# A change to a kernel

A Trainium2 kernel in raw Bass. Each change is traced through the code before it is run; then its result is given, and at the end why.

## The inputs

From the reference program:

~~~python
kernel_name = 'mk_decoder_preln_d2_seqx_r4_0ae1ba'
~~~

The reference program's inputs, by name, type and shape:

~~~text
x: float32 [2, 1024, 256]
ctx_1024: float32 [2, 77, 256]
mask_BxS2_bf0: bool [2, 77]
L0_attn_norm_w: float32 [256]
L0_attn_W_in: float32 [1024, 256]
L0_attn_conv_w: float32 [512, 1, 4]
L0_attn_conv_b: float32 [512]
L0_attn_W_x: float32 [192, 512]
L0_attn_W_dt: float32 [512, 64]
L0_attn_b_dt: float32 [512]
L0_attn_A_log: float32 [512, 64]
L0_attn_Dp: float32 [512]
L0_attn_W_out: float32 [256, 512]
L0_xattn_W_q: float32 [256, 256]
L0_xattn_W_k: float32 [256, 256]
L0_xattn_W_v: float32 [256, 256]
L0_xattn_W_o: float32 [256, 256]
L0_ffn_ln1_w: float32 [256]
L0_ffn_ln1_b: float32 [256]
L0_ffn_ln2_w: float32 [256]
L0_ffn_ln2_b: float32 [256]
L0_ffn_conv_w: float32 [256, 1, 3]
L0_ffn_attn_w: float32 [256, 768]
L0_ffn_proj_w: float32 [256, 256]
L0_ffn_router_w: float32 [256, 4]
L0_ffn_expert_wv: float32 [4, 256, 2048]
L0_ffn_expert_proj: float32 [4, 1024, 256]
L1_attn_w_qkv: float32 [768, 256]
L1_attn_w_proj: float32 [256, 256]
L1_attn_b_proj: float32 [256]
L1_xattn_W: float32 [256, 256]
L1_xattn_b: float32 [256]
L1_ffn_W1: float32 [1024, 256]
L1_ffn_b1: float32 [1024]
L1_ffn_W2: float32 [256, 1024]
L1_ffn_b2: float32 [256]
~~~

## The kernel

This version passes the check below. Parts that the changes do not touch are left out, as marked.

~~~python
from contextlib import ExitStack
import concourse.bass as bass
from concourse import mybir
F32 = mybir.dt.float32
BF16 = mybir.dt.bfloat16
I32 = mybir.dt.int32
ALU = mybir.AluOpType
ACT = mybir.ActivationFunctionType
AX = mybir.AxisListType
P = 128
B, T, D = 2, 1024, 256
N = B * T
C = D // P
W = 512
NCH = N // W
CPB = T // W
DI, DS, DC, DR = 512, 64, 4, 64
CI = DI // P
PAIR = 2
DB = P // PAIR
G, NB = DS // PAIR, DI // DB
QT = W // P
# ... lines 23 to 25 left out
TAPS = 3
EPS = 1e-5
EPS_F32 = 1.1920929e-07
NEG = -1e30
LOG1P_LEAD = -0.0031760570127516985
LOG1P_REAL = -2.4194707507333337
LOG1P_PAIRS = ((-2.035754262762534, 1.2236674890945045), (0.15859421212759264, 2.891601343913589),
# ... lines 33 to 35 left out
        self.sem, self.base = sem, 0
    def at(self, k):
        return self.base + k
    def passed(self, k):
        self.base += k
# ... lines 41 to 46 left out
    def sig(self, name):
        if name not in self.signals:
            self.signals[name] = Signal(self.ctx.enter_context(self.nc.semaphore(name)))
        return self.signals[name]
# ... lines 51 to 62 left out
def norm(k, src, dst, centre=True, eps=EPS, weight=None, bias=None, loads=(), later=(), later_in=None, fills=()):
    nc, ps = k.nc, k.ps
    mean_ready, centred, squared = k.sig("mean_ready"), k.sig("centred"), k.sig("squared")
# ... lines 66 to 69 left out
    with ExitStack() as ctx:
        sq = k.sb("norm_sq", [P, NCH, C, W], ctx=ctx)
# ... lines 72 to 90 left out
        def _(pe):
# ... lines 92 to 97 left out
            for c in range(NCH):
                pe.wait_ge(squared.sem, squared.at(c + 1))
                for b in range(C):
                    mm = pe.matmul(ps[:, VAR + c, :], k.inv[:, :], sq[:, c, b, :], start=(b == 0), stop=(b == C - 1))
                mm.then_inc(var_ready.sem, 1)
        @block.vector
        def _(dve):
# ... lines 105 to 109 left out
            for c in range(NCH):
                dve.wait_ge(var_ready.sem, var_ready.at(c + 1))
                dve.wait_ge(root_squared.sem, root_squared.at(c + 1))
                dve.scalar_tensor_tensor(rstd[:, c, :], ps[:, VAR + c, :], float(eps), r0sq[:, c, :],
                                         ALU.add, ALU.mult).then_inc(newton.sem, 1)
                dve.wait_ge(newton.sem, newton.at(c + 1))
                dve.tensor_scalar(rstd[:, c, :], rstd[:, c, :], -0.5, 1.5, ALU.mult, ALU.add).then_inc(corrected.sem, 1)
# ... lines 117 to 123 left out
        def _(act):
            def affine_chunk(c):
# ... lines 126 to 129 left out
                for b in range(C):
                    x = dst[:, b, c * W:(c + 1) * W]
                    act.activation(x, x, ACT.Identity, scale=weight[:, b:b + 1],
                                   bias=bias[:, b:b + 1] if bias is not None else 0.0).then_inc(normed.sem, 1)
            for c in range(NCH):
                if centre:
                    act.wait_ge(centred.sem, centred.at(c + 1))
                act.activation(sq[:, c, :, :], chunk(body, c), ACT.Square).then_inc(squared.sem, 1)
            for c in range(NCH):
                act.wait_ge(var_ready.sem, var_ready.at(c + 1))
                act.activation(r0[:, c, :], ps[:, VAR + c, :], ACT.Abs_reciprocal_sqrt,
                               bias=k.eps[:, 0:1] if eps == EPS else k.eps[:, 1:2]).then_inc(root_ready.sem, 1)
# ... lines 142 to 147 left out
        def _(pool):
            for n, (to, value) in enumerate(fills):
                pool.memset(to, value).then_inc(filled.sem, 1)
                pool.wait_ge(filled.sem, filled.at(n + 1))
            for c in range(BY_POOL):
                pool.wait_ge(rstd_ready.sem, rstd_ready.at(c + 1))
                if not centre:
                    pool.wait_ge(squared.sem, squared.at(c + 1))
# ... lines 156 to 162 left out
    for s in (squared, var_ready, root_ready, root_squared, newton, corrected, rstd_ready):
# ... lines 164 to 171 left out
class Tile:
    def __init__(self, products, engine, take, rows=P, cols=W, then=None):
        self.products, self.engine, self.take, self.rows, self.cols = products, engine, take, rows, cols
# ... lines 175 to 177 left out
        self.fetch, self.normalise, self.tiles, self.needs = fetch, normalise, tiles, needs
        self.attended, self.pairs, self.fetches = attended, pairs, fetches
def project(k, tiles, banks=8, pending=None, beside=()):
# ... lines 181 to 183 left out
        tiles = tiles + pending.tiles
    summed = k.sig("summed")
    taken = {"act": k.sig("taken_act"), "dve": k.sig("taken_dve")}
# ... lines 187 to 192 left out
    with nc.Block() as block:
        @block.tensor
        def _(pe):
            for n, t in enumerate(tiles):
                if n >= banks:
                    old = tiles[n - banks]
                    pe.wait_ge(taken[old.engine].sem, taken[old.engine].at(count[n - banks]))
                if n >= own:
                    pe.wait_ge(pending.attended.sem, pending.attended.at(2 * pending.needs[n - own]))
                for i, (lhs, rhs) in enumerate(t.products):
                    mm = pe.matmul(ps[0:t.rows, n % banks, 0:t.cols], lhs, rhs, start=(i == 0),
                                   stop=(i == len(t.products) - 1))
                mm.then_inc(summed.sem, 1)
        def take_all(eng, name):
            for n, t in enumerate(tiles):
                if pending and name == "dve" and n == min(own, banks):
                    pending.normalise(eng)
                if t.engine == name:
                    eng.wait_ge(summed.sem, summed.at(n + 1))
                    t.take(eng, ps[0:t.rows, n % banks, 0:t.cols]).then_inc(taken[name].sem, 1)
                    if t.then:
                        eng.wait_ge(taken[name].sem, taken[name].at(count[n]))
# ... lines 215 to 219 left out
        def _(dve):
            for n, step in enumerate(beside):
                if n:
                    dve.wait_ge(went_by.sem, went_by.at(n))
                step(dve).then_inc(went_by.sem, 1)
# ... lines 225 to 229 left out
    summed.passed(len(tiles))
    went_by.passed(len(beside))
    followed.passed(sum(1 for t in tiles if t.then))
    for name in taken:
        taken[name].passed(done[name])
# ... lines 235 to 239 left out
def copy_to(dst, func=ACT.Copy, scale=1.0):
    return lambda eng, bank: eng.activation(dst, bank, func, scale=scale)
def dve_copy_to(dst):
    return lambda eng, bank: eng.tensor_copy(dst, bank)
def steps(k, name, ops):
    chain = k.sig(name)
    with k.nc.Block() as block:
        def run(eng, mine):
            for n, (who, call) in enumerate(ops):
# ... lines 249 to 263 left out
def add_into(k, x, y):
    added = k.sig("added")
    with k.nc.Block() as block:
        @block.vector
        def _(dve):
            dve.tensor_tensor(x[:, :, 0:N // 2], x[:, :, 0:N // 2], y[:, :, 0:N // 2], ALU.add)\
               .then_inc(added.sem, 1)
            dve.tensor_tensor(x[:, 0, N // 2:N], x[:, 0, N // 2:N], y[:, 0, N // 2:N], ALU.add)\
# ... lines 272 to 274 left out
        def _(pool):
            pool.tensor_tensor(x[:, 1, N // 2:N], x[:, 1, N // 2:N], y[:, 1, N // 2:N], ALU.add)\
                .then_inc(added.sem, 1)
    added.passed(3)
def mamba(k, a):
    X = k.X
    with ExitStack() as ctx:
        room = [k.sb(n, [P, QT, NB, PAIR, DB], ctx=ctx) for n in ("dbu_even", "dbu_odd")]
# ... lines 283 to 285 left out
        vec = k.sb("mamba_vec", [P, CI, DC + 3], ctx=ctx)
# ... lines 287 to 290 left out
        norm(k, X, XN, loads=weights + [(w_out[:], a["w_out"]), (vec[:], a["mamba_vec"]), (A[:], a["a_log"]),
# ... lines 292 to 294 left out
        for b in range(B):
            with ExitStack() as bctx:
                mamba_batch(k, b, a, room, flat, w, w_out, vec, A, diag, bctx)
def scan_weights(a, flat):
    sizes = (C * 2 * DI, CI * (DR + 2 * DS), DI)
    at = [sum(sizes[:n]) for n in range(4)]
# ... lines 301 to 304 left out
def mamba_batch(k, b, a, room, flat, w, w_out, vec, A, diag, ctx):
    X = k.X
    zs = k.sb("zs", [P, CI, T], ctx=ctx)
    du_t = k.sb("du_turned", [P, T // P, DI], ctx=ctx)
    b_t = k.sb("b_turned", [P, T // P, DS], ctx=ctx)
    near = k.sb("delta_near", [P, NB, W], ctx=ctx)
    if b == 0:
        xn = flat[0].rearrange("p (c n) -> p c n", c=C)[:, :, 0:T]
    else:
        xn = flat[0][:, 0:C * T].rearrange("p (c n) -> p c n", c=C)
    with ExitStack() as c2:
        scan_inputs(k, b, flat, xn, w, vec, A, diag, zs, du_t, b_t, near, room[0], c2)
    reload = []
    if b + 1 < B:
        reload = scan_weights(a, flat[1])[1]
        reload.append((flat[0][:, 0:C * T].rearrange("p (c n) -> p c n", c=C), k.xn_rows))
    with ExitStack() as c2:
        scan(k, b, A, room, du_t, b_t, near, diag, zs, reload, c2)
    tiles = []
    for h in range(CPB):
        for m in range(C):
            prods = [(w_out[:, c, m * P:(m + 1) * P], zs[:, c, h * W:(h + 1) * W]) for c in range(CI)]
            x = X[:, m, b * T + h * W:b * T + (h + 1) * W]
            tiles.append(Tile(prods, "dve", add_bank(x)))
    project(k, tiles)
def scan_inputs(k, b, flat, xn, w, vec, A, diag, zs, du_t, b_t, near, first_dbu, ctx):
# ... lines 331 to 337 stand in the diff
    whole = k.sb("c_whole", [DS, T], ctx=ctx)
    poly = k.sb("sp_poly", [P, CI, W], ctx=ctx)
    PAIRS, ROOM = len(LOG1P_PAIRS), 3
    square = k.sb("sp_square", [P, ROOM, CI, W], ctx=ctx)
    summed, taken, taken_dve = k.sig("summed"), k.sig("taken_act"), k.sig("taken_dve")
    tapped, convolved, u_ready = k.sig("tapped"), k.sig("convolved"), k.sig("u_ready")
# ... lines 344 to 359 stand in the diff
    takes = [t for t in order if not by_dve(t)]
    takes_dve = [t for t in order if by_dve(t)]
# ... lines 362 to 406 stand in the diff
            if b:
                pe.wait_ge(again.sem, again.at(16 * 4))
            for n, (kind, h, m) in enumerate(order):
                if n >= 8:
                    old = order[n - 8]
                    sem = taken_dve if by_dve(old) else taken
                    pe.wait_ge(sem.sem, sem.at(take_no[old]))
                cols = slice(h * W, (h + 1) * W)
                out = ps[:, n % 8, :]
                if kind in ("xm", "z"):
                    o = (m + (CI if kind == "z" else 0)) * P
                    for c in range(C):
                        mm = pe.matmul(out, w_in[:, c, o:o + P], xn[:, c, cols], start=(c == 0), stop=(c == C - 1))
                elif kind == "delta":
                    if m == 0:
                        pe.wait_ge(taken.sem, taken.at(take_no["low", h, 0]))
                    mm = pe.matmul(out, w_dt[:, m * P:(m + 1) * P], low[:, cols], start=True, stop=True)
                elif kind == "B":
                    for t in range(QT):
                        at = h * W + t * P
# ... lines 427 to 434 stand in the diff
                    o, rows = (DR + DS, DS) if kind == "C" else (0, P)
                    for c in range(CI):
                        if kind == "low":
                            pe.wait_ge(u_ready.sem, u_ready.at(h * CI + c + 1))
                        mm = pe.matmul(out[0:rows, :], w_x[:, c, o:o + rows], u[:, c, cols], start=(c == 0),
                                       stop=(c == CI - 1))
                mm.then_inc(summed.sem, 1)
        @block.scalar
        def _(act):
            def take(kind, h, m, dst, func, source=None, **kw):
                tile = (kind, h, m)
                act.wait_ge(summed.sem, summed.at(index[tile] + 1))
                act.activation(dst, bank(tile) if source is None else source, func, **kw).then_inc(taken.sem, 1)
            def take_xm(h):
                for m in range(CI):
                    take("xm", h, m, xm[:, m, DC - 1 + h * W:DC - 1 + (h + 1) * W], ACT.Copy)
            def take_z(h):
                for m in range(CI):
                    take("z", h, m, zs[:, m, h * W:(h + 1) * W], ACT.Silu)
            def take_low(h):
                take("low", h, 0, low[:, h * W:(h + 1) * W], ACT.Copy)
# ... lines 456 to 484 stand in the diff
                if b == 0:
                    act.wait_ge(xn_stored.sem, xn_stored.at(16))
                for t in range(QT):
                    take("du", 0, t, du_t[:, t, :], ACT.Copy)
                for t in range(QT):
                    act.wait_ge(taken.sem, taken.at(take_no["du", 0, t]))
                    for n in range(PAIR):
                        act.activation(first_dbu[:, t, :, n, :], du_t[:, t, :].rearrange("p (b d) -> p b d", d=DB),
                                       ACT.Copy, scale=b_t[:, t, n:n + 1]).then_inc(prefilled.sem, 1)
            if b == 0:
                act.activation(A[:], A[:], ACT.Exp).then_inc(a_ready.sem, 1)
            take_xm(0)
            take_xm(1)
# ... lines 498 to 514 stand in the diff
            def convolve(h):
                for m in range(CI):
                    x = u[:, m, h * W:(h + 1) * W]
                    dve.wait_ge(taken.sem, taken.at(take_no["xm", h, m]))
                    dve.tensor_scalar(x, xm[:, m, h * W:h * W + W], vec[:, m, 0:1], None, ALU.mult)\
                       .then_inc(tapped.sem, 1)
                    for j in range(1, DC):
                        dve.wait_ge(tapped.sem, tapped.at((h * CI + m) * (DC - 1) + j + 1))
                        dve.scalar_tensor_tensor(x, xm[:, m, h * W + j:h * W + j + W], vec[:, m, j:j + 1], x,
                                                 ALU.mult, ALU.add)\
                           .then_inc((tapped if j + 1 < DC else convolved).sem, 1)
            def take(tile, dst, rows=P):
                dve.wait_ge(summed.sem, summed.at(index[tile] + 1))
                dve.tensor_copy(dst, bank(tile)[0:rows, :]).then_inc(taken_dve.sem, 1)
            dve.memset(xm[:, :, 0:DC - 1], 0.0).then_inc(tapped.sem, 1)
            dve.wait_ge(tapped.sem, tapped.at(1))
            convolve(0)
# ... lines 532 to 538 stand in the diff
        def _(pool):
            if b == 0:
                for c in range(CI):
                    pool.tensor_scalar(diag[:, c, :], k.ident[:, :], vec[:, c, DC + 2:DC + 3], None, ALU.mult)\
# ... lines 543 to 550 stand in the diff
        def _(sp):
            if b == 0:
# ... lines 553 to 572 stand in the diff
            sp.wait_ge(c_stored.sem, c_stored.at(16 * CPB))
            sp.wait_ge(d_stored.sem, d_stored.at(16 * CPB))
            sp.wait_ge(d_near.sem, d_near.at(16 * PAIR))
    summed.passed(len(order))
    taken.passed(len(takes))
    taken_dve.passed(len(takes_dve))
# ... lines 579 to 589 stand in the diff
    prefilled.passed(QT * PAIR)
    if b == 0:
        xn_stored.passed(16)
        a_ready.passed(1)
        prepared.passed(CI + 1)
    else:
        again.passed(16 * 4)
def spread_delta(k, sp, b, h, to, here):
    rows = k.d_rows[b].rearrange("(b d) t -> d b t", d=DB)
    for n in range(PAIR):
        sp.dma_start(to[n * DB:(n + 1) * DB, :, :], rows[:, :, h * W:(h + 1) * W]).then_inc(here.sem, 16)
def scan(k, b, A, room, du_t, b_t, near, diag, zs, reload, ctx):
    nc, ps = k.nc, k.ps
    GB = 4
    LOOPS = G // GB
    UNITS, QUADS = GB * NB, GB * NB // 4
    SLICES = QT * PAIR
    MADE_AT = [sum(1 for n in range(SLICES) if max(0, n - 1) <= b) for b in range(NB)]
    RING = 4
    far = k.sb(f"delta_far{b}", [P, NB, W], ctx=ctx)
    hs = k.sb(f"hs{b}", [P, RING, 4, W], ctx=ctx)
    decays = k.sb(f"decays{b}", [P, RING, W], ctx=ctx)
# ... lines 612 to 616 left out
    weighed, summed, carried = k.sig("weighed"), k.sig("states_summed"), k.sig("carried")
# ... lines 618 to 623 left out
    def at(i, n):
        return slice(i + n, i + n + 1) if isinstance(i, int) else bass.ds(i + n, 1)
# ... lines 626 to 631 left out
    def product(q, i, g, n, t):
# ... lines 633 to 636 left out
        chunk = q * QT + t
        return (room[(g + 1) % 2][:, t, :, n, :], du_t[:, chunk, :].rearrange("p (b d) -> p b d", d=DB),
                b_t[:, chunk, at(i * (GB * PAIR), (g + 1) * PAIR + n)])
    with nc.Block() as block:
        @block.sync
        def _(sp):
# ... lines 643 to 648 left out
            def body(q, i):
# ... lines 650 to 654 left out
                if isinstance(i, int) and i == LOOPS - 1 and q + 1 < CPB:
                    sp.wait_ge(summed.sem, summed.at(RING + LOOPS * QUADS))
# ... lines 657 to 660 left out
            spread_delta(k, sp, b, 1, far, far_here)
# ... lines 662 to 682 left out
        def _(act):
            act.sem_inc(made.sem, 1)
            def body(q, i):
                for s in range(UNITS):
# ... lines 687 to 690 left out
                    act.activation(decays[:, s % RING, :], (far if q else near)[:, blk, :], ACT.Exp,
                                   scale=A[:, at(i * GB, g), blk]).then_inc(decay.sem, 1)
                    for place in range(MADE_AT[blk - 1] if blk else 0, MADE_AT[blk]):
                        n, t = divmod(place, QT)
# ... lines 695 to 701 left out
        def _(dve):
            dve.sem_inc(scanned.sem, RING)
            def gate(q):
                dve.wait_ge(summed.sem, summed.at(RING + (q + 1) * LOOPS * QUADS))
# ... lines 706 to 708 left out
            def body(q, i):
                first = isinstance(i, int) and i == 0
                for s in range(UNITS):
                    quad, n = divmod(s, 4)
                    g, blk = divmod(s, NB)
                    if n == 0:
                        dve.wait_ge(summed.sem, count(summed, q, i, QUADS, quad + 1))
# ... lines 716 to 723 left out
                    dve.tensor_tensor_scan(hs[:, quad % RING, n, :], decays[:, s % RING, :], ps[:, DBU + s % RING, :],
                                           carry[:, at(i * GB, g), blk] if q else 0.0, ALU.mult, ALU.add)\
# ... lines 726 to 729 left out
        def _(pe):
            pe.sem_inc(turned.sem, 1)
            pe.sem_inc(summed.sem, RING)
# ... lines 733 to 740 left out
            def turn(q, i, s):
# ... lines 742 to 745 left out
                for t in range(QT):
# ... lines 747 to 749 left out
            def sums(q, i, quad):
# ... lines 751 to 755 left out
                mm.then_inc(summed.sem, 1)
# ... lines 757 to 776 left out
    summed.passed(STATES * QUADS + RING)
# ... lines 778 to 785 left out
def attention(k, jobs, nk, causal, recip, lag, wo, ctx):
# ... lines 787 to 802 left out
    PAIRS = len(jobs) * CPB * C
    places = [(e, qc, c) for e in range(len(jobs)) for qc in range(CPB) for c in range(C)]
    def fetch_sums(queue, here, pair):
        e, qc, c = places[pair]
        cols = slice(qc * W, (qc + 1) * W)
# ... lines 808 to 810 left out
    def normalise(dve, pair):
        e, qc, c = places[pair]
        x, inverse = jobs[e].q[:, c, qc * W:(qc + 1) * W], recip[:, pair % SLOTS, :]
        if pair < PAIRS - 1:
# ... lines 815 to 832 left out
    with ExitStack() as c2:
# ... lines 834 to 836 left out
        def _(pe):
            def scores(s):
# ... lines 839 to 843 left out
                for j in range(4):
                    m = 2 * s + j // 2
                    rows = slice(32 * j, 32 * j + 32)
# ... lines 847 to 855 left out
            def sums(s):
                job, qc, group, t, first, opens, closes = steps_of[s]
                n = ends.index(next(e for e in ends if e > s))
# ... lines 859 to 890 left out
        def _(pool):
            for pair in range(PAIRS - 1):
# ... lines 893 to 914 left out
    late = range(in_time[-1] + 1 if in_time else 0, PAIRS)
# ... lines 916 to 918 left out
    tiles, needs = [], []
    for e, job in enumerate(jobs):
# ... lines 921 to 925 left out
    fetches = [(fetched_pool[s], len(range(s, PAIRS - 1, SLOTS))) for s in range(SLOTS)]
    return Pending(lambda sp: fetch_sums(sp, fetched, PAIRS - 1), normalise_late, tiles, needs, attended, PAIRS,
                   fetches)
def maxima(k, jobs, nk, causal, prob, ctx):
    nc, ps = k.nc, k.ps
    TILES = T // P
# ... lines 932 to 949 left out
    with ExitStack() as c2:
# ... lines 951 to 955 left out
        def _(act):
            for job in jobs:
                act.activation(job.qx[:, 0], job.q, ACT.Copy, scale=k.heads[:, 0:1]).then_inc(masked_act.sem, 1)
                act.activation(job.kx[:, 0], job.kk, ACT.Identity, scale=k.heads[:, 2:3],
                               bias=k.heads[:, 4:5]).then_inc(masked_act.sem, 1)
        @block.gpsimd
        def _(pool):
            pool.wait_ge(masked_act.sem, masked_act.at(2 * NJ))
            pool.wait_ge(masked_dve.sem, masked_dve.at(2 * NJ))
            for e, job in enumerate(jobs):
# ... lines 966 to 976 left out
        def _(pe):
            for f, (e, t, o, m, room, groups, masked) in enumerate(fills):
# ... lines 979 to 984 left out
                for n, group in enumerate(groups):
                    c, par = divmod(group, 2)
                    at = n * room
                    for j in range(STRIPS):
                        strip = slice(32 * j, 32 * j + 32)
# ... lines 990 to 1004 left out
        def _(dve):
            for job in jobs:
                dve.tensor_scalar(job.qx[:, 1], job.q, k.heads[:, 1:2], None, ALU.mult).then_inc(masked_dve.sem, 1)
                dve.tensor_scalar(job.kx[:, 1], job.kk, k.heads[:, 3:4], k.heads[:, 5:6], ALU.mult, ALU.add)\
                   .then_inc(masked_dve.sem, 1)
            for f, (e, t, o, m, room, groups, _) in enumerate(fills):
# ... lines 1011 to 1017 left out
            if WIDE:
                dve.wait_ge(maxed.sem, maxed.at(NF))
                near = negmax[:, :, first_wide:TILES, :]
                dve.tensor_tensor(near, near, far[:, :, first_wide:TILES, :], ALU.min).then_inc(joined.sem, 1)
# ... lines 1022 to 1025 left out
        def _(sp):
            sp.wait_ge(copied.sem, copied.at(1))
            for e, job in enumerate(jobs):
# ... lines 1029 to 1044 left out
def add_bank(x):
    return lambda eng, bank: eng.tensor_tensor(x, x, bank, ALU.add)
def cross(k, a):
    X = k.X
    with ExitStack() as ctx:
        XN = k.sb("XN", [P, C, N], ctx=ctx)
        w = [k.sb(n, [P, C, D], ctx=ctx) for n in ("wq", "wk", "wv", "wo")]
        cx = k.sb("cx", [P, C, B * S2], ctx=ctx)
        norm(k, X, XN, loads=[(cx[:], a["ctx"])] + [(t[:], a["cross_" + n]) for t, n in zip(w, "qkvo")])
        recip = k.sb("recip", [P, B * CPB * C, W], ctx=ctx)
        jobs, tiles = [], []
        for b in range(B):
# ... lines 1057 to 1060 left out
        for b, job in enumerate(jobs):
            for m in range(C):
                cols = slice(m * P, (m + 1) * P)
# ... lines 1064 to 1073 left out
def decoder(k, a):
    X = k.X
    with ExitStack() as ctx:
        H2 = k.sb("H2", [P, C, N], ctx=ctx)
        vec = k.sb("ffn_vec", [P, C, 4 + TAPS], ctx=ctx)
        with ExitStack() as c1:
            norm(k, X, H2, loads=[(vec[:], a["ffn_vec"])])
# ... lines 1081 to 1084 left out
            norm(k, H2, HN, weight=vec[:, :, 0], bias=vec[:, :, 1],
                 loads=[(w[:], a["ffn_attn"]), (wo[:], a["ffn_proj"]), (rope[:], a["rope"])])
            qs = [k.sb("q", [P, C, T], ctx=c1) for b in range(B)]
            recip = k.sb("recip", [P, 2, W], ctx=c1)
            pending = None
            for b in range(B):
                with ExitStack() as c2:
                    pending = causal_batch(k, b, HN, H2, vec, w, wo, rope, qs[b], recip, pending, c2)
            project(k, [], pending=pending)
        experts(k, a, H2, vec)
def causal_batch(k, b, HN, H2, vec, w, wo, rope, q, recip, pending, ctx):
    kk = k.sb("kk", [P, C, T], ctx=ctx)
    v = k.sb("v", [P, T // P, D], ctx=ctx)
    with ExitStack() as c2:
# ... lines 1099 to 1101 left out
        for c in range(C):
            x = HN[:, c, b * T:(b + 1) * T]
            ops.append(("dve", lambda e, c=c, x=x: e.tensor_scalar(hc[:, c, :], x, vec[:, c, 6:7], None, ALU.mult)))
            for d in (1, 2):
                ops.append(("dve", lambda e, c=c, x=x, d=d: e.scalar_tensor_tensor(
                    hc[:, c, d:T], x[:, 0:T - d], vec[:, c, 6 - d:7 - d], hc[:, c, d:T], ALU.mult, ALU.add)))
        steps(k, "chain", ops)
        tiles = []
        for h in range(CPB):
            cols = slice(h * W, (h + 1) * W)
            for n, (dst, table, into) in enumerate(((q, 0, None), (turned[:, 0], 1, q), (kk, 0, None),
                                                    (turned[:, 1], 1, kk))):
                for m in range(C):
                    prods = [(w[:, c, n * D + m * P:n * D + (m + 1) * P], hc[:, c, cols]) for c in range(C)]
                    x, y = dst[:, m, cols], into[:, m, cols] if into else None
                    tiles.append(Tile(prods, "dve", lambda e, bank, x=x, table=table, cols=cols:
                                      e.tensor_tensor(x, bank, rope[:, table, cols], ALU.mult),
                                      then=(lambda e, x=x, y=y: e.tensor_tensor(y, y, x, ALU.add)) if into else None))
# ... lines 1120 to 1122 left out
        project(k, tiles, pending=pending)
    return attention(k, [Job(q[:], kk[:], v, H2[:, :, b * T:(b + 1) * T])], T, True, recip, 3, wo, ctx)
def experts(k, a, H2, vec):
# ... lines 1126 to 1129 left out
    with ExitStack() as ctx:
# ... lines 1131 to 1135 left out
        before = k.sb("before", [P, P], ctx=ctx)
# ... lines 1137 to 1141 left out
        norm(k, H2, HN, weight=vec[:, :, 2], bias=vec[:, :, 3],
# ... lines 1143 to 1151 left out
        with nc.Block() as block:
# ... lines 1153 to 1168 left out
            def _(dve):
                for h in range(NCH):
                    dve.wait_ge(turned.sem, turned.at(h + 1))
                    x = X[:, :, h * W:(h + 1) * W]
                    dve.tensor_tensor(x, x, ps[:, 2 * h:2 * h + 2, :], ALU.add).then_inc(added.sem, 1)
# ... lines 1174 to 1177 left out
def sort_tokens(k, X, H2, HN, wr, before, counts, rows, slot, expert):
# ... lines 1179 to 1181 left out
    with ExitStack() as ctx:
# ... lines 1183 to 1200 left out
        with nc.Block() as block:
# ... lines 1202 to 1229 left out
            def _(pool):
                pool.tensor_tensor(X[:], X[:], H2[:], ALU.add).then_inc(added.sem, 1)
                pool.wait_ge(added.sem, added.at(1))
            @block.vector
            def _(dve):
                nonlocal steps_taken
                def step(instruction):
                    nonlocal steps_taken
                    steps_taken += 1
                    instruction.then_inc(sorting.sem, 1)
                    dve.wait_ge(sorting.sem, sorting.at(steps_taken))
# ... lines 1241 to 1246 left out
                step(dve.tensor_reduce(best[:], logits, AX.X, ALU.max))
                step(dve.tensor_tensor(pick[:], logits, by(best[:], [P, TT, E_], "p (t a) -> p t a", a=1), ALU.is_ge))
                for x in range(1, E_):
                    step(dve.tensor_tensor(free[:], free[:], pick[:, :, x - 1], ALU.subtract))
                    last = dve.tensor_tensor(pick[:, :, x], pick[:, :, x], free[:], ALU.mult)
                    if x < E_ - 1:
                        step(last)
                last.then_inc(picked.sem, 1)
                dve.wait_ge(counted.sem, counted.at(1))
                for e in range(E_):
                    scan = dve.tensor_tensor_scan(upto[:, e, :], ones[:, 0:TT], total[:, e, :], 0.0, ALU.mult, ALU.add)
                    step(scan)
                step(dve.tensor_tensor(over[:], upto[:, :, TT - 1:TT].broadcast_to([P, E_, TT]),
                                       by(counts[:, 0:TT], [P, E_, TT], "p (a t) -> p a t", a=1), ALU.is_gt))
                step(dve.tensor_reduce(tiles_of[:], over[:], AX.X, ALU.add))
                step(dve.tensor_tensor_scan(tiles_upto[:], ones[:, 0:E_], tiles_of[:], 0.0, ALU.mult, ALU.add))
                step(dve.tensor_tensor(past[:], by(counts[0:1, TT:TT + NT], [1, NT, E_ - 1], "p (s a) -> p s a", a=1),
                                       by(tiles_upto[0:1, 0:E_ - 1], [1, NT, E_ - 1], "p (a e) -> p a e", a=1),
                                       ALU.is_ge))
                step(dve.tensor_reduce(expert_f[:], past[:], AX.X, ALU.add))
                step(dve.tensor_copy(expert[0:1, 0:NT], expert_f[:]))
                step(dve.tensor_tensor(tiles_upto[:], tiles_upto[:], tiles_of[:], ALU.subtract))
                step(dve.tensor_tensor(place[:], upto[:], total, ALU.subtract))
                step(dve.tensor_tensor(place[:], place[:], rank, ALU.add))
                step(dve.scalar_tensor_tensor(place[:], by(tiles_upto[:], [P, E_, TT], "p (e a) -> p e a", a=1),
                                              float(P), place[:], ALU.mult, ALU.add))
                step(dve.tensor_tensor(place[:], place[:], pick[:].rearrange("p t e -> p e t"), ALU.mult))
                step(dve.tensor_reduce(slot_f[:], place[:].rearrange("p e t -> p t e"), AX.X, ALU.add))
                step(dve.tensor_copy(slot[:], slot_f[:]))
# ... lines 1276 to 1449 left out
def linear(k, a):
    nc, ps, X = k.nc, k.ps, k.X
    with ExitStack() as ctx:
# ... lines 1453 to 1455 left out
        bias = k.sb("lbias", [P, C], ctx=ctx)
        same = k.sb("same_head", [P, P], ctx=ctx)
        norm(k, X, XN, loads=[(w[:], a["lin_qkv"]), (wo[:], a["lin_proj"]), (bias[:], a["lin_bias"]),
# ... lines 1459 to 1463 left out
        tiles = []
        for t in range(N // P):
            prods = [(XN[:, c, t * P:(t + 1) * P], w[:, c, D:3 * D]) for c in range(C)]
            tiles.append(Tile(prods, "act", lambda e, bank, t=t: e.activation(kt[:, t, 0:D], bank[:, 0:D], ACT.Relu)))
# ... lines 1468 to 1471 left out
        for h in range(NCH):
            for m in range(C):
                prods = [(w[:, c, m * P:(m + 1) * P], XN[:, c, h * W:(h + 1) * W]) for c in range(C)]
                tiles.append(Tile(prods, "act", copy_to(q[:, m, h * W:(h + 1) * W], ACT.Relu)))
        project(k, tiles)
        ctxw = k.sb("ctxw", [P, B, C, P], ctx=ctx)
        ksw = k.sb("ksw", [P, B, C, P], ctx=ctx)
        ones = k.sb("lones", [P, P], ctx=ctx)
        steps(k, "chain", [("dve", lambda e: e.memset(ones[:], 1.0))])
        tiles = []
        for b in range(B):
            for c in range(C):
                tok = range(b * T // P, (b + 1) * T // P)
                kc = slice(c * P, (c + 1) * P)
                for dst, right in ((ctxw, [vt[:, t, kc] for t in tok]), (ksw, [ones[:] for t in tok])):
                    tiles.append(Tile([(kt[:, t, kc], r) for t, r in zip(tok, right)], "dve",
                                      lambda e, bank, dst=dst, b=b, c=c: e.tensor_tensor(dst[:, b, c, :], bank, same[:],
# ... lines 1489 to 1493 left out
        summed, root, root_sq = k.sig("lin_summed"), k.sig("lin_root"), k.sig("lin_root_sq")
# ... lines 1495 to 1498 left out
        with nc.Block() as block:
            @block.tensor
            def _(pe):
                def products(n):
                    h, c = divmod(n, C)
                    cols = slice(h * W, (h + 1) * W)
# ... lines 1505 to 1507 left out
                    pe.matmul(ps[:, SUM + n % 2, :], ctxw[:, h // CPB, c, :], q[:, c, cols], start=True, stop=True)\
                      .then_inc(summed.sem, 1)
# ... lines 1510 to 1524 left out
            def _(act):
                for n in range(NT):
                    act.wait_ge(summed.sem, summed.at(n + 1))
                    if n >= 2:
                        act.wait_ge(attended.sem, attended.at(n - 1))
                    act.activation(r0[:, n % 2, :], ps[:, Z + n % 2, :], ACT.Abs_reciprocal_sqrt,
                                   bias=k.eps[:, 1:2]).then_inc(root.sem, 1)
# ... lines 1532 to 1534 left out
            def _(dve):
                def attend(n):
# ... lines 1537 to 1539 left out
                    dve.scalar_tensor_tensor(x, ps[:, Z + n % 2, :], EPS_F32, r, ALU.add, ALU.mult).then_inc(newton.sem, 1)
# ... lines 1541 to 1545 left out
                def add(h):
                    for m in range(C):
                        x = X[:, m, h * W:(h + 1) * W]
                        dve.wait_ge(projected.sem, projected.at(h * C + m + 1))
                        dve.scalar_tensor_tensor(x, ps[:, OUT + (h % 2) * C + m, :], bias[:, m:m + 1], x,
                                                 ALU.add, ALU.add).then_inc(added.sem, 1)
                for n in range(NT):
                    attend(n)
                    if n % C == C - 1 and n > C:
                        add(n // C - 1)
                add(NCH - 1)
        for s in (summed, root, root_sq, attended, projected, added):
            s.passed(NT)
        newton.passed(2 * NT)
def cross_one(k, a):
    nc, ps, X = k.nc, k.ps, k.X
    G = W // P
    with ExitStack() as ctx:
        XN = k.sb("XN", [P, C, N], ctx=ctx)
        w = k.sb("w_one", [P, C, D], ctx=ctx)
        bias = k.sb("one_bias", [P, C], ctx=ctx)
        cx = k.sb("cx", [P, C, B * S2], ctx=ctx)
# ... lines 1568 to 1578 left out
        tiles = []
# ... lines 1580 to 1590 left out
        tiles = []
# ... lines 1592 to 1624 left out
        tiles = []
# ... lines 1626 to 1657 left out
        tiles = []
# ... lines 1659 to 1664 left out
        project(k, tiles, beside=ternary_steps(w2[:], r[:, 1:2], room[:]))
        tiles = []
# ... lines 1667 to 1801 left out
~~~

## The check

Each version is built for the chip and then run in the instruction-level simulator with its race detector on. The run must end, and the outputs must be finite and agree with the reference within bounds. A version can fail by a data race, a semaphore race, a deadlock, NaN or inf, wrong values, a read of memory that it has not written, or a refusal by the build. The simulator fills memory that was never written with NaN and refuses most reads of bytes that still belong to an earlier tile. The race detector takes semaphore waits and drains, with what follows from them, as order. Queue order serves between TensorE's matmuls and transposes, except in the row-tile case below; on another engine it does not order a compute instruction's write after an earlier compute instruction's read, whatever the distance. It also counts as data races, when nothing orders them, two engines on one PSUM bank and 32-partition quadrant, reads included; two matmuls from different row tiles of one tiling mode into one bank and quadrant; and two Pool instructions in which different Q7 cores both read or both write the same 16 partitions, the cores being counted from each operand's start partition. A wait on an engine's compute instruction covers its earlier compute instructions. Most reads of SBUF or PSUM bytes last written under another tensor's name are refused, padding included.

## Change 1, to the kernel above

~~~diff
--- before.py
+++ after.py
@@ -331,7 +331,7 @@
     nc, ps = k.nc, k.ps
     w_in, w_x, w_dt = w
     xm = k.sb("xm", [P, CI, DC - 1 + T], ctx=ctx)
-    e_ = xm[:, :, :].rearrange("p c n -> p (c n)")[:, 0:CPB * CI * W].rearrange("p (h c n) -> p h c n", h=CPB, c=CI)
+    e_ = du_t[:, :, :].rearrange("p (h c) n -> p h c n", h=CPB)
     u = k.sb("u", [P, CI, T], ctx=ctx)
     delta = k.sb("delta", [P, CI, T], ctx=ctx)
     low = k.sb("low", [P, T], ctx=ctx)
@@ -344,16 +344,15 @@
     c_stored, u_stored, d_stored, d_near = k.sig("c_stored"), k.sig("u_stored"), k.sig("d_stored"), k.sig("d_near")
     xn_stored, again = k.sig("xn_stored"), k.sig("inputs_again")
     magnitude, e_ready = k.sig("magnitude"), k.sig("e_ready")
-    squared, positive = k.sig("squared"), k.sig("positive")
-    soft_dve, soft_pool = k.sig("soft_dve"), k.sig("soft_pool")
+    squared = k.sig("squared")
+    soft = k.sig("soft")
     prefilled = k.sig("prefilled")
-    DVE_PART = CI - 1
-    SOFT_DVE, SOFT_POOL = PAIRS + 3, 2 * PAIRS + 4
+    SOFT = PAIRS + 3
     a_ready, prepared = k.sig("a_ready"), k.sig("prepared")
     order = [(kind, h, m) for kind, h, tiles in (("xm", 0, CI), ("xm", 1, CI), ("z", 0, CI), ("low", 0, 1),
-                                                 ("C", 0, 1), ("delta", 0, CI), ("B", 0, 1), ("z", 1, CI),
-                                                 ("low", 1, 1), ("C", 1, 1), ("delta", 1, CI), ("B", 1, 1),
-                                                 ("du", 0, QT), ("du", 1, QT)) for m in range(tiles)]
+                                                 ("delta", 0, CI), ("C", 0, 1), ("low", 1, 1),
+                                                 ("delta", 1, CI), ("C", 1, 1), ("B", 0, 1), ("B", 1, 1),
+                                                 ("z", 1, CI), ("du", 0, QT), ("du", 1, QT)) for m in range(tiles)]
     index = {t: n for n, t in enumerate(order)}
     def by_dve(tile):
         return tile[0] == "C" or tile[0] == "du" and tile[1] == 1
@@ -362,45 +361,24 @@
     take_no = {t: n + 1 for some in (takes, takes_dve) for n, t in enumerate(some)}
     def bank(tile):
         return ps[:, index[tile] % 8, :]
-    def softplus_dve(dve, h):
-        cols, part = slice(h * W, (h + 1) * W), slice(0, DVE_PART)
-        x, e, p = delta[:, part, cols], e_[:, h, part, :], poly[:, part, :]
-        n = h * SOFT_DVE
+    def softplus(dve, h):
+        cols = slice(h * W, (h + 1) * W)
+        x, e = delta[:, :, cols], e_[:, h]
+        n = h * SOFT
         for f, (_, b) in enumerate(LOG1P_PAIRS):
             dve.wait_ge(squared.sem, squared.at(h * PAIRS + f + 1))
             if f:
-                dve.wait_ge(soft_dve.sem, soft_dve.at(n + f))
-            sq = square[:, (h * PAIRS + f) % ROOM, part, :]
-            dve.scalar_tensor_tensor(p, sq, b, p if f else e, ALU.add, ALU.mult).then_inc(soft_dve.sem, 1)
-        dve.wait_ge(soft_dve.sem, soft_dve.at(n + PAIRS))
-        dve.scalar_tensor_tensor(p, e, LOG1P_REAL, p, ALU.add, ALU.mult).then_inc(soft_dve.sem, 1)
-        dve.wait_ge(soft_dve.sem, soft_dve.at(n + PAIRS + 1))
-        dve.wait_ge(positive.sem, positive.at(h + 1))
-        dve.scalar_tensor_tensor(x, p, LOG1P_LEAD, x, ALU.mult, ALU.add).then_inc(soft_dve.sem, 1)
-        dve.wait_ge(soft_dve.sem, soft_dve.at(n + PAIRS + 2))
+                dve.wait_ge(soft.sem, soft.at(n + f))
+            dve.scalar_tensor_tensor(poly[:], square[:, (h * PAIRS + f) % ROOM], b, poly[:] if f else e,
+                                     ALU.add, ALU.mult).then_inc(soft.sem, 1)
+        dve.wait_ge(soft.sem, soft.at(n + PAIRS))
+        dve.scalar_tensor_tensor(poly[:], e, LOG1P_REAL, poly[:], ALU.add, ALU.mult).then_inc(soft.sem, 1)
+        dve.wait_ge(soft.sem, soft.at(n + PAIRS + 1))
+        dve.wait_ge(taken.sem, taken.at(take_no["delta", h, CI - 1]))
+        dve.scalar_tensor_tensor(x, poly[:], LOG1P_LEAD, x, ALU.mult, ALU.add).then_inc(soft.sem, 1)
+        dve.wait_ge(soft.sem, soft.at(n + PAIRS + 2))
         dve.wait_ge(u_stored.sem, u_stored.at(16 * (h + 1)))
-        dve.tensor_tensor(u[:, part, cols], x, u[:, part, cols], ALU.mult).then_inc(soft_dve.sem, 1)
-    def softplus_pool(pool, h):
-        cols, part = slice(h * W, (h + 1) * W), slice(DVE_PART, CI)
-        x, e, p = delta[:, part, cols], e_[:, h, part, :], poly[:, part, :]
-        n = h * SOFT_POOL
-        def step(instruction):
-            nonlocal n
-            n += 1
-            instruction.then_inc(soft_pool.sem, 1)
-            pool.wait_ge(soft_pool.sem, soft_pool.at(n))
-        pool.wait_ge(e_ready.sem, e_ready.at(h + 1))
-        step(pool.tensor_scalar(p, e, LOG1P_LEAD, LOG1P_LEAD * LOG1P_REAL, ALU.mult, ALU.add))
-        step(pool.tensor_tensor(p, p, e, ALU.mult))
-        for f, (_, b) in enumerate(LOG1P_PAIRS):
-            sq = square[:, (h * PAIRS + f) % ROOM, part, :]
-            pool.wait_ge(squared.sem, squared.at(h * PAIRS + f + 1))
-            step(pool.tensor_scalar(sq, sq, 1.0, b, ALU.mult, ALU.add))
-            step(pool.tensor_tensor(p, p, sq, ALU.mult))
-        pool.wait_ge(positive.sem, positive.at(h + 1))
-        step(pool.tensor_tensor(x, x, p, ALU.add))
-        pool.wait_ge(u_stored.sem, u_stored.at(16 * (h + 1)))
-        step(pool.tensor_tensor(u[:, part, cols], x, u[:, part, cols], ALU.mult))
+        dve.tensor_tensor(u[:, :, cols], x, u[:, :, cols], ALU.mult).then_inc(soft.sem, 1)
     with nc.Block() as block:
         @block.tensor
         def _(pe):
@@ -427,8 +405,7 @@
                         mm = pe.transpose(out[:, t * P:(t + 1) * P], low[:, at:at + P], k.ident[:])
                 elif kind == "du":
                     at = h * W + m * P
-                    pe.wait_ge(soft_dve.sem, soft_dve.at((h + 1) * SOFT_DVE))
-                    pe.wait_ge(soft_pool.sem, soft_pool.at((h + 1) * SOFT_POOL))
+                    pe.wait_ge(soft.sem, soft.at((h + 1) * SOFT))
                     for c in range(CI):
                         mm = pe.transpose(out[:, c * P:(c + 1) * P], u[:, c, at:at + P], k.ident[:])
                 else:
@@ -456,29 +433,29 @@
             def take_b(h):
                 turned = bank(("B", h, 0)).rearrange("p (t n) -> p t n", t=QT)
                 take("B", h, 0, b_t[:, h * QT:(h + 1) * QT, :], ACT.Copy, source=turned[:, :, DR:P])
-            def take_delta(h):
+            def magnitude_of(h):
                 for m in range(CI):
-                    take("delta", h, m, delta[:, m, h * W:(h + 1) * W], ACT.Identity, bias=vec[:, m, DC + 1:DC + 2])
+                    act.wait_ge(summed.sem, summed.at(index["delta", h, m] + 1))
+                    act.activation(e_[:, h, m, :], bank(("delta", h, m)), ACT.Abs, bias=vec[:, m, DC + 1:DC + 2])\
+                       .then_inc(magnitude.sem, 1)
+            def positive_of(h):
+                for m in range(CI):
+                    take("delta", h, m, delta[:, m, h * W:(h + 1) * W], ACT.Relu, bias=vec[:, m, DC + 1:DC + 2])
             def silu_u(h):
                 for m in range(CI):
                     act.wait_ge(convolved.sem, convolved.at(h * CI + m + 1))
                     x = u[:, m, h * W:(h + 1) * W]
                     act.activation(x, x, ACT.Silu, bias=vec[:, m, DC:DC + 1]).then_inc(u_ready.sem, 1)
             def exponential(h):
-                x = delta[:, :, h * W:(h + 1) * W]
-                act.wait_ge(taken.sem, taken.at(take_no["delta", h, CI - 1]))
-                act.activation(e_[:, h], x, ACT.Abs).then_inc(magnitude.sem, 1)
-                act.wait_ge(magnitude.sem, magnitude.at(h + 1))
+                act.wait_ge(magnitude.sem, magnitude.at((h + 1) * CI))
                 act.activation(e_[:, h], e_[:, h], ACT.Exp, scale=-1.0).then_inc(e_ready.sem, 1)
-                act.activation(x, x, ACT.Relu).then_inc(positive.sem, 1)
                 act.wait_ge(e_ready.sem, e_ready.at(h + 1))
-            def squares(h):
-                for f in range(PAIRS):
+            def squares(h, which):
+                for f in which:
                     n = h * PAIRS + f
                     if n >= ROOM:
                         old_h, old_f = divmod(n - ROOM, PAIRS)
-                        act.wait_ge(soft_dve.sem, soft_dve.at(old_h * SOFT_DVE + old_f + 1))
-                        act.wait_ge(soft_pool.sem, soft_pool.at(old_h * SOFT_POOL + 2 * old_f + 4))
+                        act.wait_ge(soft.sem, soft.at(old_h * SOFT + old_f + 1))
                     act.activation(square[:, n % ROOM], e_[:, h], ACT.Square, bias=k.roots[:, f:f + 1])\
                        .then_inc(squared.sem, 1)
             def first_products():
@@ -498,17 +475,20 @@
             silu_u(0)
             take_z(0)
             take_low(0)
-            take_delta(0)
+            magnitude_of(0)
+            silu_u(1)
+            exponential(0)
+            squares(0, range(ROOM))
+            positive_of(0)
+            take_low(1)
+            magnitude_of(1)
+            squares(0, range(ROOM, PAIRS))
+            exponential(1)
+            positive_of(1)
             take_b(0)
-            silu_u(1)
+            take_b(1)
+            squares(1, range(PAIRS))
             take_z(1)
-            exponential(0)
-            squares(0)
-            take_low(1)
-            take_delta(1)
-            take_b(1)
-            exponential(1)
-            squares(1)
             first_products()
         @block.vector
         def _(dve):
@@ -532,7 +512,7 @@
             convolve(1)
             for h in range(CPB):
                 take(("C", h, 0), whole[:, h * W:(h + 1) * W], rows=DS)
-                softplus_dve(dve, h)
+                softplus(dve, h)
             for t in range(QT):
                 take(("du", 1, t), du_t[:, QT + t, :])
         @block.gpsimd
@@ -543,8 +523,6 @@
                         .then_inc(prepared.sem, 1)
                 pool.wait_ge(a_ready.sem, a_ready.at(1))
                 pool.tensor_scalar(A[:], A[:], -1.0, None, ALU.mult).then_inc(prepared.sem, 1)
-            for h in range(CPB):
-                softplus_pool(pool, h)
             if b == 0:
                 pool.wait_ge(prepared.sem, prepared.at(CI + 1))
         @block.sync
@@ -553,20 +531,28 @@
                 both = flat[0].rearrange("p (c n) -> p c n", c=C)
                 sp.dma_start(k.xn_rows, both[:, :, T:2 * T]).then_inc(xn_stored.sem, 16)
             d_rows = k.d_rows[b].rearrange("(c p) t -> p c t", p=P)
-            for h in range(CPB):
+            def store_u(h):
                 cols = slice(h * W, (h + 1) * W)
                 sp.wait_ge(u_ready.sem, u_ready.at((h + 1) * CI))
                 sp.dma_start(k.u_rows[b][:, :, cols], u[:, :, cols]).then_inc(u_stored.sem, 16)
+            def store_c(h):
+                cols = slice(h * W, (h + 1) * W)
                 sp.wait_ge(taken_dve.sem, taken_dve.at(take_no["C", h, 0]))
                 sp.dma_start(k.c_rows[b][:, cols], whole[:, cols]).then_inc(c_stored.sem, 16)
-                if h == 0:
-                    sp.wait_ge(u_ready.sem, u_ready.at(2 * CI))
-                sp.wait_ge(soft_dve.sem, soft_dve.at(h * SOFT_DVE + PAIRS + 2))
-                sp.wait_ge(soft_pool.sem, soft_pool.at(h * SOFT_POOL + 2 * PAIRS + 3))
+            def store_delta(h):
+                cols = slice(h * W, (h + 1) * W)
+                sp.wait_ge(soft.sem, soft.at(h * SOFT + PAIRS + 2))
                 sp.dma_start(d_rows[:, :, cols], delta[:, :, cols]).then_inc(d_stored.sem, 16)
-                if h == 0:
-                    sp.wait_ge(d_stored.sem, d_stored.at(16))
-                    spread_delta(k, sp, b, 0, near, d_near)
+            store_u(0)
+            sp.wait_ge(u_stored.sem, u_stored.at(16))
+            store_u(1)
+            store_c(0)
+            sp.wait_ge(c_stored.sem, c_stored.at(16))
+            store_delta(0)
+            sp.wait_ge(d_stored.sem, d_stored.at(16))
+            spread_delta(k, sp, b, 0, near, d_near)
+            store_c(1)
+            store_delta(1)
             if b == 0:
                 sp.wait_ge(xn_stored.sem, xn_stored.at(16))
             sp.wait_ge(u_stored.sem, u_stored.at(16 * CPB))
@@ -579,11 +565,10 @@
     tapped.passed(CPB * CI * (DC - 1) + 1)
     for s in (convolved, u_ready):
         s.passed(CPB * CI)
-    soft_dve.passed(CPB * SOFT_DVE)
-    soft_pool.passed(CPB * SOFT_POOL)
+    soft.passed(CPB * SOFT)
     squared.passed(CPB * PAIRS)
-    for s in (magnitude, e_ready, positive):
-        s.passed(CPB)
+    magnitude.passed(CPB * CI)
+    e_ready.passed(CPB)
     for s in (c_stored, u_stored, d_stored):
         s.passed(16 * CPB)
     d_near.passed(16 * PAIR)
~~~

### Trace

1. Hunks in order.
 - `e_` becomes a view of `du_t` instead of `xm`.
 - Signals `positive`, `soft_dve` and `soft_pool` go; `soft` comes, with `SOFT = PAIRS + 3`.
 - `order` is rearranged, which changes indices, banks and `take_no`.
 - One DVE `softplus` over all four CI tiles replaces the DVE and Pool halves.
 - The PE `du` wait is on `soft` alone.
 - On ACT, `magnitude_of` reads PSUM into `e_`, `positive_of` writes `delta` by Relu, and `squares` takes a range; the sequence of calls changes.
 - Pool loses its softplus.
 - SP is split into `store_u`, `store_c` and `store_delta`, reordered.
 - `passed` counts follow.

2. Shape of `e_`. `du_t` is [P, 8, 512]; `"p (h c) n -> p h c n"` with h=2 gives [P, 2, 4, 512], and W = 512. So `e_[:, h, m, :]` is `du_t[:, 4h+m, :]`. `poly[:]` and `square[:, k]` are [P, 4, 512], and `delta[:, :, cols]` matches. No tile grows.

3. New numbering: xm0 0-3, xm1 4-7, z0 8-11, low0 12, delta0 13-16, C0 17, low1 18, delta1 19-22, C1 23, B0 24, B1 25, z1 26-29, du0 30-33, du1 34-37. `take_no` is right only if each engine takes in this order. ACT calls: xm0, xm1, z0, low0, `positive_of(0)`, low1, `positive_of(1)`, B0, B1, z1, du0. That is the filtered order exactly. DVE: C0, C1, du1, also exact.

4. Can PE overwrite a delta bank between the two ACT reads? Tile 13 sits in bank 5; `magnitude_of(0)` reads it without incrementing `taken`, and `positive_of(0)` reads it last and increments. Tile 21 reuses bank 5 and waits `taken.at(take_no[old])`, old being delta0 m=0, the Relu. That wait covers ACT's earlier Abs. Tile 16 is bank 0, reused by 24, under the same rule. C0 is bank 1, reused by 25 after `taken_dve`.

5. Does holding those banks deadlock? `magnitude_of(1)` needs 19-22. Tile 19 needs 11 (z0) and low1 taken; 20 needs 12; 21 and 22 need 13 and 14, from `positive_of(0)`, which ACT issues earlier, as it does `take_low(1)`. Low1 (18) needs `u_ready` 5..8, from `silu_u(1)`, already issued; that needs `convolve(1)`, which precedes DVE's C0. For delta0, 13-16 need 5-8 taken and low0 taken, all earlier on ACT. Progress holds here.

6. Later tiles: 23 and 24 need 15 and 16; 25 needs C0; 26-29 need 18-21, so `positive_of(1)`, before B0's take on ACT. du0 30-33 need 22, 23, 24, 25 and `soft.at(SOFT)`. du1 34-37 need 26-29 and `soft.at(2*SOFT)`. `squares(1, ...)` precedes `take_z(1)`, and nothing that its `soft` waits need stands behind `take_z(1)`, so nothing turns back.

7. The `squares` slots. The pair list continues past two printed pairs, so PAIRS is at least 3; its exact value is left out. `range(ROOM)` at h=0 is n=0..2, no wait. With PAIRS 4 as an example: n=3 waits soft 1; n=4 waits 2; n=5 waits 3; n=6 waits 4; n=7 has old (1, 0) and waits SOFT+1. The DVE reader of (h, f) raises soft to h*SOFT+f+1, so each value is the slot's reader. With PAIRS 3 the range(ROOM, PAIRS) call is empty and the formula still holds. DVE reaches softplus(0) after C0, tile 17, needing only z0's 9 taken; so ACT's wait for soft 1 before `exponential(1)` is met.

8. Count in `softplus`: PAIRS products, then real root, lead-add, u multiply, giving PAIRS+3 = SOFT. In-place `poly` steps wait n+f, n+PAIRS, n+PAIRS+1. At h=1, f=0 has no soft wait and overwrites `poly`; its last reader, the lead-add of h=0, was waited by `soft.at(n + PAIRS + 2)` before the u multiply. Closed. `x` as an input was written by the four Relus, covered by `taken.at(take_no["delta", h, CI - 1])`, which replaces `positive`.

9. Is `e_` ordered? Four Abs per half raise `magnitude` by 4; `exponential` waits `(h + 1) * CI`, i.e. 4 then 8. Exp is followed by ACT's `e_ready.at(h + 1)`, then squares. DVE reads `e` after `squared.at(h * PAIRS + 1)`, a square issued after that completion. So Exp's write is ordered ahead of DVE without a wait on `e_ready`. The removed Pool wait had only Pool as its user.

10. The riskiest overlap: du takes land on `e_`. ACT writes `du_t[:, t]` for t 0..3 = `e_[:, 0]` after summed of tiles 30+, whose transposes wait `soft.at(SOFT)`. That covers all DVE reads of `e_[:, 0]`, and each waited `squared`, so ACT's square reads too. DVE writes `du_t[:, 4+t]` = `e_[:, 1]` after tiles 34+, behind `soft.at(2 * SOFT)`; ACT's squares(1) are covered by DVE's last `squared` wait. The name stays `du_t`, and all eight rows are rewritten before the scan reads them.

11. `u` half 0 is overwritten by DVE; PE readers are low0 and C0, and DVE took C0 first through `summed`. C1 does the same for half 1. PE's C has no `u_ready` wait, but low of the same half precedes it on PE and waits all four. The DMA reading `u` is covered by `u_stored.at(16 * (h + 1))`.

12. Could one DMA's increments meet another's wait? The Trainium skill's DMA page warns that two DMAs in flight sharing a semaphore can pass a wait early. SP waits `u_stored.at(16)` before `store_u(1)`, `c_stored.at(16)` before `store_c(1)`, and `d_stored.at(16)` before `store_delta(1)`. No intermediate value is ambiguous. `d_near` is waited only at 32. `store_delta` waits h*SOFT+PAIRS+2, the lead-add. SP's chain needs `u_ready` 8, C0, then soft, none of which needs a later SP store: softplus(0) needs u_stored 16 only.

13. z1 moved late: PE reads `xn` in `flat[0]`, and `first_products` writes `room[0]`. Tiles 26-29 precede du0, whose `summed` ACT waits for, so the overwrite follows. B0 and B1 read `low` after delta's m=0 wait for that half on PE. `b_t` is used as scale after ACT's wait on taken du0, which covers `take_b`.

14. Operands: ACT reading PSUM fp32 with a [P,1] bias and writing SBUF is legal; the page on ScalarE gives func(scale*in + bias), so Abs and Relu both see the biased value and the softplus formula is unchanged. `passed`: soft 2*SOFT, magnitude 8, e_ready 2, all matching. At b=1 Pool has no instruction, which removes waits only for Pool work.

15. Weighing: the riskiest new access is the du take over `e_` in `du_t`, closed by `pe.wait_ge(soft.sem, soft.at((h + 1) * SOFT))` plus the `squared` waits behind it. Second is the double PSUM read, closed by `taken` at the Relu. No fault was found; the forecast is a pass, with PAIRS and the helper bodies left out as remaining uncertainty.

Verdict before the run: it passes the check (chance of passing: 90 in 100).

### Result

The version passed the check. It also gave the right result on a Trainium2 chip.

## Why change 1 passed

A near version failed with a data race:

~~~text
RaceCondition: Single-core race (core 0)
WRITE(xm_32) without proper synchronization with prior op READ(xm_32) which is DVE instruction #67, but this WRITE is only synchronized with DVE instructions through #63.
[cut]
~~~

From that version to this one:

~~~diff
--- before.py
+++ after.py
@@ -332,5 +332,5 @@
     w_in, w_x, w_dt = w
     xm = k.sb("xm", [P, CI, DC - 1 + T], ctx=ctx)
-    e_ = xm[:, :, :].rearrange("p c n -> p (c n)")[:, 0:CPB * CI * W].rearrange("p (h c n) -> p h c n", h=CPB, c=CI)
+    e_ = du_t[:, :, :].rearrange("p (h c) n -> p h c n", h=CPB)
     u = k.sb("u", [P, CI, T], ctx=ctx)
     delta = k.sb("delta", [P, CI, T], ctx=ctx)
~~~

The riskiest place is the first write of `e_`. ACT now calls `magnitude_of(0)` before `silu_u(1)`, so the Abs results may land while DVE still runs `convolve(1)`.

`e_ = du_t[:, :, :].rearrange("p (h c) n -> p h c n", h=CPB)` keeps them out of `xm`. The near version kept `e_` as a view of `xm`. There half 0 covers flat elements 0 to 2047, while `convolve(1)` reads elements 512 to 1026 for m=0 and 1539 to 2053 for m=1.

At that point ACT had waited on `convolved` only for half 0, in `silu_u(0)`. The message says so: a write to `xm_32` is ordered with DVE through #63 but not with the read #67. Likely #63 ends `convolve(0)`, #67 is an early read in `convolve(1)`, and the write is an Abs; the cut message does not name it.

The kernel before the change was protected because `silu_u(1)`, with its waits on `convolved`, stood ahead of `exponential(0)`. The rule, from the check's text, is that only waits and drains order ACT's write after DVE's read.

In `du_t` the later du copies are held by `pe.wait_ge(soft.sem, soft.at((h + 1) * SOFT))`.

The trace in hindsight. The forecast was right. Steps 9 and 10 decided it: they order every user of `e_` in its new place, through `magnitude`, `e_ready`, `squared`, `soft` and `summed`.

The trace never asked why `e_` left `xm`. It did not note that the Abs writes now precede ACT's wait for `convolve(1)`, which is the near version's fault; step 2 checks only shape.

Step 13 rests on left-out lines for how `flat[0]` and `room[0]` relate, and step 7 on an unprinted PAIRS, though its slot formula holds for 3 and for 4. The result settles both doubts for this kernel. The recounted tile numbers (C0 17, low1 18, du0 30-33) and the `passed` totals agree with the code.

To carry over. When a change moves a scratch write earlier on one engine, list the other engine's reads of the buffer that the scratch aliases and find the wait that came before the old place. If that wait now comes later, either wait for those reads before the moved write or put the scratch in bytes that are idle at that time; the next writer of its bytes must be ordered after the scratch's last reader.
